# Linear layer with shared and per-sample gathered low-rank corrections

A Trainium2 kernel in raw Bass, and a series of changes to it. Each change is traced through the code, then its result is given.

The kernel computes 2,048 samples by 1,024 outputs in 16 tiles of 128 samples, taken in six groups of up to three tiles. The sync queue loads activations into `x_raw` and weight chunks into three `staging` slots; the scalar engine makes float32r high parts, the vector and gpsimd engines make the residual low parts, and the tensor engine accumulates three products of these parts in `main_ps`. For the per-sample correction, one-hot matmuls pack a group's table entries onto 128 partitions, gpsimd gathers their rows in eight chunks through three `rows` slots, the vector engine sums the weighted rows into `acc`, and a `select` matmul returns them to their samples. The last row of each table, the common matrix and the bias enter through transposes of `low`, and entries beyond 128 in a group are added by a conditional pass at the end. Explicit semaphores order all engines and slots.

## The inputs

The reference program's inputs, by name, type and shape:

~~~text
r_x: float32 [2048, 1024]
r_user_indices: int32 [2048]
r_item_indices: int32 [2048]
L0_rec_W_base: float32 [1024, 1024]
L0_rec_b_base: float32 [1024]
L0_rec_A: float32 [16, 1024]
L0_rec_B_user: float32 [1250, 1024, 16]
L0_rec_B_item: float32 [1250, 1024, 16]
L0_rec_W_common: float32 [1024, 16]
~~~

## The kernel

This version passes the check below.

~~~python
from contextlib import ExitStack
import concourse.bass as bass
from concourse import mybir
P = 128
BATCH, IN_F, OUT_F, R = 2048, 1024, 1024, 16
ROWS = 1250
TABLES = 2
KC = IN_F // P
BANK = 512
HALVES = OUT_F // BANK
TILES = BATCH // P
GT = 3
GROUPS = -(-TILES // GT)
GS = GT * P
COLS = TILES * TABLES
GC = GT * TABLES
RB = 2
CHUNKS = R // RB
CHUNK = RB * OUT_F
SLOTS = 3
WSLOTS = 3
XH = KC // 2
ABSENT = float(1 << 16)
TABLE_CHUNKS = TABLES * ROWS * CHUNKS
INFO = 2 + 2 * R
LO = 64
NL = LO + TABLES * R
NC = LO + R + 1
CH = 2 * R + 1
def tiles_of(g):
    return range(g * GT, min((g + 1) * GT, TILES))
def samples_of(g):
    return len(tiles_of(g)) * P
def rec_kernel(nc, idx, x_t, w_t, a_t, bias, common_t, table, out):
    f32, f32r, i32 = mybir.dt.float32, mybir.dt.float32r, mybir.dt.int32
    ALU, ACT, AX = mybir.AluOpType, mybir.ActivationFunctionType, mybir.AxisListType
    table_chunks = table.rearrange("n (c k) -> (n c) k", c=CHUNKS)
    ctx = ExitStack()
    with ctx:
        def sb(name, shape, dt=f32):
            return ctx.enter_context(nc.sbuf_tensor(name, shape, dt))
        def pb(name, shape):
            return ctx.enter_context(nc.psum_tensor(name, shape, f32))
        def sem(name):
            return ctx.enter_context(nc.semaphore(name))
        w_hi = sb("w_hi", [P, KC, OUT_F], f32r)
        w_lo = sb("w_lo", [P, KC, OUT_F], f32r)
        x_raw = sb("x_raw", [P, 2, XH * GS])
        x_hi = sb("x_hi", [P, 2, KC, GS], f32r)
        x_lo = sb("x_lo", [P, 2, KC, GS], f32r)
        a_raw = sb("a_raw", [P, KC, R])
        a_hl = sb("a_hl", [P, KC, 2 * R], f32r)
        last_w = sb("last_w", [NL, OUT_F], f32r)
        common_w = sb("common_w", [NC, OUT_F], f32r)
        at_sb = sb("at_sb", [2 * R, GS])
        a_part = sb("a_part", [P, GT, R])
        a_all = sb("a_all", [P, TILES, R])
        a_split = sb("a_split", [P, GT, 2, R])
        low = sb("low", [P, GT, NL + NC])
        last_t = sb("last_t", [NL, 2, GS], f32r)
        common_a = sb("common_a", [NC, 2, GS], f32r)
        idx_i = sb("idx_i", [P, COLS], i32)
        row = sb("row", [P, COLS])
        wrap = sb("wrap", [P, COLS])
        in_mask = sb("in_mask", [P, GROUPS * GC])
        last_mask = sb("last_mask", [P, COLS])
        counts = sb("counts", [P, 2, GROUPS * GC])
        first = sb("first", [P, GROUPS, GC + 1])
        place = sb("place", [P, GROUPS * GC])
        info = sb("info", [P, TILES, TABLES, INFO], f32r)
        sample = sb("sample", [P, TILES])
        count_f = sb("count_f", [P, GS])
        ident = sb("ident", [P, P])
        onehot = sb("onehot", [P, GC, P], f32r)
        entry_row = sb("entry_row", [P, 2])
        entry_sample = sb("entry_sample", [P, GROUPS])
        entry_a = sb("entry_a", [P, 2 * R])
        a_entry = sb("a_entry", [P, R])
        first_chunk = sb("first_chunk", [P, 1])
        chunk_no = sb("chunk_no", [P, CHUNKS])
        fetch = sb("fetch", [P, 2, CHUNKS], i32)
        select = sb("select", [P, 2, GS], f32r)
        rows = sb("rows", [P, SLOTS, CHUNK])
        staging = sb("staging", [P, WSLOTS, OUT_F])
        out_sb = staging[:, 0:2, :]
        acc_sb = sb("acc", [P, OUT_F])
        acc = acc_sb[:, :]
        ones, below = acc_sb[:, 0:P], acc_sb[:, P:2 * P]
        last_raw = staging[0:NL, KC % WSLOTS, :]
        common_raw = staging[0:NC, (KC + 1) % WSLOTS, :]
        acc_hi = sb("acc_hi", [P, OUT_F], f32r)
        acc_lo = sb("acc_lo", [P, OUT_F], f32r)
        longest = sb("longest", [P, 1])
        longest_i = sb("longest_i", [P, 1], i32)
        over = sb("over", [P, COLS])
        over_chunk = sb("over_chunk", [P, COLS])
        over_fetch_all = x_raw[:, 0, 0:COLS * CHUNKS].bitcast(i32).rearrange("p (c k) -> p c k", k=CHUNKS)
        over_fetch = sb("over_fetch", [P, TABLES, CHUNKS], i32)
        over_a = sb("over_a", [P, TABLES, R])
        main_ps = [pb(f"main_ps{i}", [P, OUT_F]) for i in range(GT)]
        ps_a = pb("ps_a", [P, BANK])
        ps_b = pb("ps_b", [P, BANK])
        at_ps = ps_a[0:2 * R, 0:GS]
        common_ps = ps_a[0:NC, 0:GS]
        entry_row_ps = ps_a[:, GS:GS + 2]
        entry_a_ps = ps_a[:, GS:GS + 2 * R]
        a_ps = ps_b[:, 0:GT * 2 * R].rearrange("p (t r) -> p t r", r=2 * R)
        counts_ps = ps_b[:, 0:2 * COLS]
        last_ps = ps_b[0:NL, P:P + GS]
        idx_loaded, a_loaded = sem("idx_loaded"), sem("a_loaded")
        last_loaded, common_loaded = sem("last_loaded"), sem("common_loaded")
        x_loaded = [sem(f"x_loaded{i}") for i in range(2)]
        w_loaded = [sem(f"w_loaded{i}") for i in range(WSLOTS)]
        gathered = [sem(f"gathered{i}") for i in range(SLOTS)]
        stored = [sem(f"stored{i}") for i in range(2)]
        consts_ready, ones_made = sem("consts_ready"), sem("ones_made")
        rows_cleared, common_cleared = sem("rows_cleared"), sem("common_cleared")
        a_hi_done, x_hi_done, w_hi_done = sem("a_hi_done"), sem("x_hi_done"), sem("w_hi_done")
        at_copied, low_copied, shared_hi = sem("at_copied"), sem("low_copied"), sem("shared_hi")
        info_ready, common_spread = sem("info_ready"), sem("common_spread")
        acc_hi_done, evacuated = sem("acc_hi_done"), sem("evacuated")
        x_lo_done = [sem("x_lo_done_dve"), sem("x_lo_done_pool")]
        w_lo_done = [sem("w_lo_done_dve"), sem("w_lo_done_pool")]
        dve_step, a_lo_done = sem("dve_step"), sem("a_lo_done")
        in_mask_ready, counts_taken, onehot_ready = sem("in_mask_ready"), sem("counts_taken"), sem("onehot_ready")
        entry_row_taken, entry_a_taken = sem("entry_row_taken"), sem("entry_a_taken")
        fetch_ready, select_ready = sem("fetch_ready"), sem("select_ready")
        a_taken, a_split_ready, low_ready = sem("a_taken"), sem("a_split_ready"), sem("low_ready")
        rows_used, acc_lo_done, shared_ready = sem("rows_used"), sem("acc_lo_done"), sem("shared_ready")
        longest_ready = sem("longest_ready")
        counts_done, at_done, a_done = sem("counts_done"), sem("at_done"), sem("a_done")
        entry_row_done, entry_a_done, low_t_done = sem("entry_row_done"), sem("entry_a_done"), sem("low_t_done")
        x_used, tile_done = sem("x_used"), sem("tile_done")
        over_ready, over_used = sem("over_ready"), sem("over_used")
        over_gathered = [sem(f"over_gathered{i}") for i in range(2)]
        over_stored, over_cleared, over_turn = sem("over_stored"), sem("over_cleared"), sem("over_turn")
        CONSTS = 9
        def x_half(buf, g, half):
            return buf[:, g % 2, half * XH:(half + 1) * XH, 0:samples_of(g)]
        def x_raw_half(g, half):
            n = samples_of(g)
            return x_raw[:, half, 0:XH * n].rearrange("p (k b) -> p k b", b=n)
        def wait_x_lo(eng, g, half):
            eng.wait_ge(x_lo_done[half], g + 1)
        def wait_w_lo(eng, k):
            eng.wait_ge(w_lo_done[k % 2], k // 2 + 1)
        def make_x_lo(eng, g, half):
            eng.wait_ge(x_hi_done, 2 * g + half + 1)
            eng.tensor_tensor(x_half(x_lo, g, half), x_raw_half(g, half), x_half(x_hi, g, half).bitcast(f32),
                              ALU.subtract).then_inc(x_lo_done[half], 1)
        def make_w_lo(eng, k):
            eng.wait_ge(w_hi_done, k + 1)
            eng.tensor_tensor(w_lo[:, k, :], staging[:, k % WSLOTS, :], w_hi[:, k, :].bitcast(f32),
                              ALU.subtract).then_inc(w_lo_done[k % 2], 1)
        block = ctx.enter_context(nc.Block())
        @block.sync
        def _(sp):
            def load_x(g, half):
                if g >= 1:
                    wait_x_lo(sp, g - 1, half)
                n = samples_of(g)
                at = g * KC * GS + half * XH * n
                sp.dma_start(x_raw[:, half, 0:XH * n], x_t[:, at:at + XH * n]).then_inc(x_loaded[half], 16)
            def stage_free(n):
                if n >= WSLOTS:
                    wait_w_lo(sp, n - WSLOTS)
            def load_w(k):
                stage_free(k)
                sp.dma_start(staging[:, k % WSLOTS, :], w_t[:, k, :]).then_inc(w_loaded[k % WSLOTS], 16)
            sp.dma_start(idx_i[:, :], idx).then_inc(idx_loaded, 16)
            sp.dma_start(a_raw[:, :, :], a_t).then_inc(a_loaded, 16)
            load_x(0, 0)
            load_w(0)
            load_x(0, 1)
            for k in range(1, 6):
                load_w(k)
            load_x(1, 0)
            load_x(1, 1)
            for k in range(6, KC):
                load_w(k)
            stage_free(KC)
            for part in range(3):
                for tab in range(TABLES):
                    at = (part * TABLES + tab) * R
                    sp.dma_start(last_raw[at:at + R, :],
                                 table[(tab + 1) * ROWS - 1, :].rearrange("(r o) -> r o", r=R)).then_inc(last_loaded, 16)
            stage_free(KC + 1)
            for at in (0, R, LO):
                sp.dma_start(common_raw[at:at + R, :], common_t).then_inc(common_loaded, 16)
            for at in (2 * R, LO + R):
                sp.dma_start(common_raw[at:at + 1, :], bias).then_inc(common_loaded, 16)
            for t in range(TILES):
                if t % GT == 0 and t // GT + 2 < GROUPS:
                    load_x(t // GT + 2, 0)
                    load_x(t // GT + 2, 1)
                sp.wait_ge(evacuated, t + 1)
                sp.dma_start(out[t * P:(t + 1) * P, :], out_sb[:, t % 2, :]).then_inc(stored[t % 2], 16)
            for i in range(2):
                sp.wait_ge(stored[i], 16 * (TILES // 2))
        @block.gpsimd
        def _(pool):
            pool.memset(ones, 1.0).then_inc(ones_made, 1)
            pool.memset(in_mask[:, COLS:GROUPS * GC], 0.0).then_inc(consts_ready, 1)
            pool.memset(counts[:, :, :], 0.0).then_inc(consts_ready, 1)
            pool.memset(first[:, :, 0:1], 0.0).then_inc(consts_ready, 1)
            pool.iota(count_f[:, :], pattern=[[1, GS]], base=1, channel_multiplier=0,
                      allow_small_or_imprecise_dtypes=True).then_inc(consts_ready, 1)
            pool.iota(chunk_no[:, :], pattern=[[1, CHUNKS]], base=-CHUNKS, channel_multiplier=0,
                      allow_small_or_imprecise_dtypes=True).then_inc(consts_ready, 1)
            whole = TILES // GT * GT
            pool.iota(sample[:, 0:whole], pattern=[[0, whole // GT], [P, GT]], base=1, channel_multiplier=1,
                      allow_small_or_imprecise_dtypes=True).then_inc(consts_ready, 1)
            pool.iota(sample[:, whole:TILES], pattern=[[P, TILES - whole]], base=1, channel_multiplier=1,
                      allow_small_or_imprecise_dtypes=True).then_inc(consts_ready, 1)
            pool.wait_ge(ones_made, 1)
            pool.affine_select(out=below, in_=ones, compare_op=ALU.is_gt, fill=0.0, base=0,
                               pattern=[[1, P]], channel_multiplier=-1).then_inc(consts_ready, 1)
            pool.affine_select(out=ident[:, :], in_=ones, compare_op=ALU.is_equal, fill=0.0, base=0,
                               pattern=[[1, P]], channel_multiplier=-1).then_inc(consts_ready, 1)
            for s in range(SLOTS):
                pool.memset(rows[:, s, :], 0.0).then_inc(rows_cleared, 1)
            make_x_lo(pool, 0, 1)
            make_w_lo(pool, 1)
            pool.memset(common_w[:, :].bitcast(f32), 0.0).then_inc(common_cleared, 1)
            pool.memset(low[:, :, NL:NL + NC], 0.0).then_inc(common_cleared, 1)
            pool.wait_ge(common_cleared, 2)
            for bias_row in (2 * R, LO + R):
                pool.memset(low[:, :, NL + bias_row:NL + bias_row + 1], 1.0).then_inc(common_cleared, 1)
            pool.wait_ge(rows_cleared, SLOTS)
            def gather(g, chunks):
                pool.wait_ge(fetch_ready, g + 1)
                for c in chunks:
                    n = g * CHUNKS + c
                    if n >= SLOTS:
                        pool.wait_ge(rows_used, n - SLOTS + 1)
                    pool.indirect_dma_start(
                        out=rows[:, n % SLOTS, :], out_offset=None, in_=table_chunks,
                        in_offset=bass.IndirectOffsetOnAxis(ap=fetch[:, g % 2, c:c + 1], axis=0),
                        bounds_check=TABLE_CHUNKS - 1, oob_is_err=False).then_inc(gathered[n % SLOTS], 16)
            gather(0, range(SLOTS))
            make_w_lo(pool, 3)
            make_w_lo(pool, 5)
            make_x_lo(pool, 1, 1)
            gather(0, range(SLOTS, SLOTS + 1))
            make_w_lo(pool, 7)
            gather(0, range(SLOTS + 1, CHUNKS))
            gather(1, range(SLOTS))
            make_x_lo(pool, 2, 1)
            gather(1, range(SLOTS, CHUNKS))
            for g in range(2, GROUPS):
                gather(g, range(CHUNKS))
                if g + 1 < GROUPS:
                    make_x_lo(pool, g + 1, 1)
            pool.wait_ge(longest_ready, 1)
            for i in range(2):
                pool.wait_ge(stored[i], 16 * (TILES // 2))
            last_chunk = pool.to_reg(TABLE_CHUNKS - 1)
            with pool.If(pool.value_load(longest_i[0:1, 0:1], min_val=0, max_val=GC * P) > P):
                pool.sem_inc(over_turn, 1)
                with pool.Fori(0, TILES) as t:
                    pool.wait_ge(over_ready, t + 1)
                    pool.sem_inc(over_cleared, 1)
                    for n in range(TABLES * CHUNKS):
                        if n >= 2:
                            pool.wait_ge(over_used, t * (TABLES * CHUNKS) + n - 1)
                            pool.sem_inc(over_cleared, 1)
                        pool.indirect_dma_start(
                            out=rows[:, n % 2, :], out_offset=None, in_=table_chunks,
                            in_offset=bass.IndirectOffsetOnAxis(
                                ap=over_fetch[:, n // CHUNKS, n % CHUNKS:n % CHUNKS + 1], axis=0),
                            bounds_check=last_chunk, oob_is_err=False).then_inc(over_gathered[n % 2], 16)
                    pool.wait_ge(over_used, (t + 1) * (TABLES * CHUNKS))
                    pool.sem_inc(over_cleared, 1)
                    pool.dma_start(out[bass.ds(t * P, P), :], acc, accum_op=ALU.add).then_inc(over_stored, 16)
                    pool.wait_ge(over_stored, t * 16 + 16)
                    pool.sem_inc(over_turn, 1)
        @block.scalar
        def _(act):
            def make_x_hi(g, half):
                act.wait_ge(x_loaded[half], 16 * (g + 1))
                if g >= 2:
                    act.wait_ge(x_used, g - 1)
                act.activation(x_half(x_hi, g, half), x_raw_half(g, half), ACT.Copy).then_inc(x_hi_done, 1)
            def make_w_hi(k):
                act.wait_ge(w_loaded[k % WSLOTS], 16 * (k // WSLOTS + 1))
                act.activation(w_hi[:, k, :], staging[:, k % WSLOTS, :], ACT.Copy).then_inc(w_hi_done, 1)
            def copy_at(g):
                act.wait_ge(at_done, g + 1)
                if g >= 1:
                    act.wait_ge(a_done, g)
                n = samples_of(g)
                act.activation(at_sb[:, 0:n], at_ps[:, 0:n], ACT.Copy).then_inc(at_copied, 1)
            def spread_a(g):
                act.wait_ge(a_split_ready, 2 * (g + 1))
                ts, n = tiles_of(g), len(tiles_of(g))
                split = a_split[:, 0:n, :, :].rearrange("p t s r -> p t (s r)")
                act.activation(info[:, ts[0]:ts[-1] + 1, :, 2:INFO],
                               split.unsqueeze(2).broadcast_to([P, n, TABLES, 2 * R]), ACT.Copy).then_inc(info_ready, 1)
                if g == 0:
                    act.wait_ge(common_cleared, 4)
                else:
                    act.wait_ge(low_t_done, g)
                act.activation(low[:, 0:n, NL:NL + 2 * R], split, ACT.Copy).then_inc(common_spread, 1)
                act.activation(low[:, 0:n, NL + LO:NL + LO + R], a_split[:, 0:n, 0, :], ACT.Copy).then_inc(common_spread, 1)
            def copy_low(g):
                act.wait_ge(low_t_done, g + 1)
                if g >= 2:
                    act.wait_ge(tile_done, GT * (g - 1))
                n = samples_of(g)
                act.activation(last_t[:, g % 2, 0:n], last_ps[:, 0:n], ACT.Copy).then_inc(low_copied, 1)
                act.activation(common_a[:, g % 2, 0:n], common_ps[:, 0:n], ACT.Copy).then_inc(low_copied, 1)
            def make_acc_hi(g):
                act.wait_ge(rows_used, CHUNKS * (g + 1))
                if g >= 1:
                    act.wait_ge(tile_done, GT * g)
                act.activation(acc_hi[:, :], acc, ACT.Copy).then_inc(acc_hi_done, 1)
            def evacuate(t):
                act.wait_ge(tile_done, t + 1)
                if t >= 2:
                    act.wait_ge(stored[t % 2], 16 * (t // 2))
                act.activation(out_sb[:, t % 2, :], main_ps[t % GT][:, :], ACT.Copy).then_inc(evacuated, 1)
            act.wait_ge(a_loaded, 16)
            act.activation(a_hl[:, :, 0:R], a_raw[:, :, :], ACT.Copy, scale=2.0).then_inc(a_hi_done, 1)
            make_x_hi(0, 0)
            make_w_hi(0)
            make_x_hi(0, 1)
            make_w_hi(1)
            make_w_hi(2)
            copy_at(0)
            make_w_hi(3)
            spread_a(0)
            make_w_hi(4)
            make_w_hi(5)
            make_x_hi(1, 0)
            make_x_hi(1, 1)
            copy_low(0)
            make_w_hi(6)
            make_w_hi(7)
            act.wait_ge(last_loaded, 16 * 3 * TABLES)
            act.activation(last_w[:, :], last_raw, ACT.Copy).then_inc(shared_hi, 1)
            act.wait_ge(common_loaded, 16 * 5)
            act.activation(common_w[0:CH, :], common_raw[0:CH, :], ACT.Copy).then_inc(shared_hi, 1)
            act.activation(common_w[LO:NC, :], common_raw[LO:NC, :], ACT.Copy).then_inc(shared_hi, 1)
            copy_at(1)
            make_acc_hi(0)
            evacuate(0)
            spread_a(1)
            evacuate(1)
            evacuate(2)
            copy_low(1)
            make_x_hi(2, 0)
            make_x_hi(2, 1)
            copy_at(2)
            make_acc_hi(1)
            evacuate(3)
            evacuate(4)
            spread_a(2)
            copy_low(2)
            for g in range(2, GROUPS):
                t, more = g * GT, g + 1 < GROUPS
                if more:
                    make_x_hi(g + 1, 0)
                    make_x_hi(g + 1, 1)
                    copy_at(g + 1)
                evacuate(t - 1)
                make_acc_hi(g)
                if more:
                    spread_a(g + 1)
                evacuate(t)
                if more:
                    copy_low(g + 1)
                    evacuate(t + 1)
        @block.vector
        def _(dve):
            steps = [0]
            def link(ins):
                steps[0] += 1
                ins.then_inc(dve_step, 1)
                dve.wait_ge(dve_step, steps[0])
            def take_a(g):
                ts, n = tiles_of(g), len(tiles_of(g))
                t0, t1 = ts[0], ts[-1] + 1
                dve.wait_ge(a_done, g + 1)
                link(dve.tensor_copy(a_part[:, 0:n, :], a_ps[:, 0:n, 0:R]))
                dve.tensor_tensor(a_all[:, t0:t1, :], a_part[:, 0:n, :], a_ps[:, 0:n, R:2 * R],
                                  ALU.add).then_inc(a_taken, 1)
                dve.wait_ge(a_taken, g + 1)
                if g >= 1:
                    dve.wait_ge(common_spread, 2 * g)
                dve.tensor_copy(a_split[:, 0:n, 0, :].bitcast(f32r), a_all[:, t0:t1, :]).then_inc(a_split_ready, 1)
                dve.wait_ge(a_split_ready, 2 * g + 1)
                dve.tensor_tensor(a_split[:, 0:n, 1, :].bitcast(f32r), a_all[:, t0:t1, :], a_split[:, 0:n, 0, :],
                                  ALU.subtract).then_inc(a_split_ready, 1)
                dve.wait_ge(a_split_ready, 2 * (g + 1))
                if g >= 1:
                    dve.wait_ge(low_t_done, g)
                both = [P, n, TABLES, R]
                mask = last_mask[:, t0 * TABLES:t1 * TABLES].rearrange("p (t u) -> p t u", u=TABLES)
                mask = mask.unsqueeze(3).broadcast_to(both)
                for part, which in enumerate((0, 1, 0)):
                    masked = low[:, 0:n, part * TABLES * R:(part + 1) * TABLES * R]
                    dve.tensor_tensor(masked.rearrange("p t (u r) -> p t u r", u=TABLES),
                                      a_split[:, 0:n, which, :].unsqueeze(2).broadcast_to(both), mask,
                                      ALU.mult).then_inc(low_ready, 1)
            def make_onehot(g):
                if g >= 1:
                    dve.wait_ge(entry_a_done, g)
                n = len(tiles_of(g)) * TABLES
                dve.tensor_tensor(onehot[:, 0:n, :], count_f[:, 0:P].unsqueeze(1).broadcast_to([P, n, P]),
                                  place[:, g * GC:g * GC + n].unsqueeze(2).broadcast_to([P, n, P]),
                                  ALU.is_equal).then_inc(onehot_ready, 1)
            def take_rows(g):
                dve.wait_ge(entry_row_done, g + 1)
                dve.tensor_copy(entry_row[:, :], entry_row_ps).then_inc(entry_row_taken, 1)
                dve.wait_ge(entry_row_taken, g + 1)
                link(dve.tensor_copy(entry_sample[:, g:g + 1], entry_row[:, 0:1]))
                link(dve.tensor_scalar(first_chunk[:, :], entry_row[:, 1:2], 0.0, ABSENT, ALU.is_equal, ALU.mult))
                link(dve.tensor_scalar(first_chunk[:, :], first_chunk[:, :], entry_row[:, 1:2], float(CHUNKS),
                                       ALU.add, ALU.mult))
                dve.tensor_scalar(fetch[:, g % 2, :], chunk_no[:, :], first_chunk[:, 0:1], None,
                                  ALU.add).then_inc(fetch_ready, 1)
            def take_entries(g):
                dve.wait_ge(entry_a_done, g + 1)
                dve.tensor_copy(entry_a[:, :], entry_a_ps).then_inc(entry_a_taken, 1)
                dve.wait_ge(entry_a_taken, g + 1)
                link(dve.tensor_tensor(a_entry[:, :], entry_a[:, 0:R], entry_a[:, R:2 * R], ALU.add))
                if g >= 2:
                    dve.wait_ge(tile_done, GT * (g - 1))
                n = samples_of(g)
                dve.tensor_scalar(select[:, g % 2, 0:n], count_f[:, 0:n], entry_sample[:, g:g + 1], None,
                                  ALU.is_equal).then_inc(select_ready, 1)
            def multiply_rows(rows_r, a_r, start):
                if start:
                    return dve.tensor_scalar(acc, rows_r, a_r, None, ALU.mult)
                return dve.scalar_tensor_tensor(acc, rows_r, a_r, acc, ALU.mult, ALU.add)
            def row_products(g, chunks):
                for c in chunks:
                    n = g * CHUNKS + c
                    dve.wait_ge(gathered[n % SLOTS], 16 * (n // SLOTS + 1))
                    for j in range(RB):
                        r = c * RB + j
                        ins = multiply_rows(rows[:, n % SLOTS, j * OUT_F:(j + 1) * OUT_F], a_entry[:, r:r + 1], r == 0)
                        if j < RB - 1:
                            link(ins)
                    ins.then_inc(rows_used, 1)
                    dve.wait_ge(rows_used, n + 1)
            def make_acc_lo(g):
                if g >= 1:
                    dve.wait_ge(tile_done, GT * g)
                dve.wait_ge(acc_hi_done, g + 1)
                dve.tensor_tensor(acc_lo[:, :], acc, acc_hi[:, :].bitcast(f32), ALU.subtract).then_inc(acc_lo_done, 1)
                dve.wait_ge(acc_lo_done, g + 1)
            dve.wait_ge(a_hi_done, 1)
            dve.scalar_tensor_tensor(a_hl[:, :, R:2 * R], a_raw[:, :, :], 2.0, a_hl[:, :, 0:R].bitcast(f32),
                                     ALU.mult, ALU.subtract).then_inc(a_lo_done, 1)
            dve.wait_ge(idx_loaded, 16)
            link(dve.tensor_copy(row[:, :], idx_i[:, :]))
            link(dve.tensor_scalar(wrap[:, :], row[:, :], 0.0, float(ROWS), ALU.is_lt, ALU.mult))
            link(dve.tensor_tensor(row[:, :], row[:, :], wrap[:, :], ALU.add))
            link(dve.tensor_scalar(row[:, :], row[:, :], 0.0, float(ROWS - 1), ALU.max, ALU.min))
            dve.wait_ge(consts_ready, CONSTS)
            dve.tensor_scalar(in_mask[:, 0:COLS], row[:, :], float(ROWS - 1), None, ALU.is_lt).then_inc(in_mask_ready, 1)
            make_x_lo(dve, 0, 0)
            make_w_lo(dve, 0)
            link(dve.tensor_scalar(last_mask[:, :], row[:, :], float(ROWS - 1), None, ALU.is_ge))
            row_v = row[:, :].rearrange("p (t u) -> p t u", u=TABLES)
            for tab in range(TABLES):
                link(dve.tensor_scalar(row_v[:, :, tab], row_v[:, :, tab], float(tab * ROWS + 1), None, ALU.add))
            link(dve.tensor_copy(info[:, :, :, 1], row_v))
            link(dve.tensor_copy(info[:, :, :, 0], sample[:, :].unsqueeze(2).broadcast_to([P, TILES, TABLES])))
            dve.wait_ge(counts_done, 1)
            dve.tensor_copy(counts[:, :, 0:COLS], counts_ps.rearrange("p (s c) -> p s c", s=2)).then_inc(counts_taken, 1)
            dve.wait_ge(counts_taken, 1)
            total = counts[:, 1, :].rearrange("p (g j) -> p g j", j=GC)
            for j in range(GC):
                link(dve.tensor_tensor(first[:, :, j + 1], first[:, :, j], total[:, :, j], ALU.add))
            place_v = place[:, :].rearrange("p (g j) -> p g j", j=GC)
            link(dve.tensor_tensor(place_v, counts[:, 0, :].rearrange("p (g j) -> p g j", j=GC),
                                   first[:, :, 0:GC], ALU.add))
            dve.wait_ge(in_mask_ready, 1)
            link(dve.scalar_tensor_tensor(place[:, :], place[:, :], 1.0, in_mask[:, :], ALU.add, ALU.mult))
            make_onehot(0)
            make_w_lo(dve, 2)
            take_rows(0)
            take_a(0)
            make_w_lo(dve, 4)
            take_entries(0)
            make_onehot(1)
            row_products(0, range(0, 2))
            make_w_lo(dve, 6)
            make_x_lo(dve, 1, 0)
            row_products(0, range(2, 5))
            take_rows(1)
            row_products(0, range(5, CHUNKS))
            dve.wait_ge(shared_hi, 3)
            dve.tensor_tensor(last_w[LO:NL, :], last_raw[LO:NL, :], last_w[LO:NL, :].bitcast(f32),
                              ALU.subtract).then_inc(shared_ready, 1)
            dve.tensor_tensor(common_w[LO:NC, :], common_raw[LO:NC, :], common_w[LO:NC, :].bitcast(f32),
                              ALU.subtract).then_inc(shared_ready, 1)
            make_acc_lo(0)
            take_a(1)
            take_entries(1)
            make_onehot(2)
            row_products(1, range(0, 4))
            take_rows(2)
            make_x_lo(dve, 2, 0)
            row_products(1, range(4, CHUNKS))
            make_acc_lo(1)
            take_a(2)
            take_entries(2)
            for g in range(2, GROUPS):
                more = g + 1 < GROUPS
                if more:
                    make_onehot(g + 1)
                row_products(g, range(0, 4))
                if more:
                    take_rows(g + 1)
                row_products(g, range(4, CHUNKS))
                if more:
                    make_x_lo(dve, g + 1, 0)
                    take_a(g + 1)
                make_acc_lo(g)
                if more:
                    take_entries(g + 1)
            link(dve.tensor_reduce(longest[:, :], first[:, :, GC], axis=AX.X, op=ALU.max))
            dve.tensor_copy(longest_i[:, :], longest[:, :]).then_inc(longest_ready, 1)
            dve.wait_ge(longest_ready, 1)
            with dve.If(dve.value_load(longest_i[0:1, 0:1], min_val=0, max_val=GC * P) > P):
                link(dve.tensor_scalar(over[:, :], place[:, 0:COLS], float(P), None, ALU.is_gt))
                link(dve.tensor_scalar(over_chunk[:, :], over[:, :], -ABSENT, ABSENT, ALU.mult, ALU.add))
                link(dve.tensor_tensor(over_chunk[:, :], over_chunk[:, :], row[:, :], ALU.add))
                link(dve.tensor_scalar(over_chunk[:, :], over_chunk[:, :], float(CHUNKS), None, ALU.mult))
                link(dve.tensor_tensor(over_fetch_all[:, :, :],
                                       over_chunk[:, :].unsqueeze(2).broadcast_to([P, COLS, CHUNKS]),
                                       chunk_no[:, :].unsqueeze(1).broadcast_to([P, COLS, CHUNKS]), ALU.add))
                with dve.Fori(0, TILES) as t:
                    before = steps[0]
                    per_turn = TABLES + TABLES * (R - CHUNKS)
                    def turn_link(ins, n):
                        ins.then_inc(dve_step, 1)
                        dve.wait_ge(dve_step, t * per_turn + (before + n))
                    dve.wait_ge(over_turn, t + 1)
                    for tab in range(TABLES):
                        turn_link(dve.tensor_scalar(over_a[:, tab, :], a_all[:, bass.ds(t, 1), :].squeeze(1),
                                                    over[:, bass.ds(t * TABLES + tab, 1)], None, ALU.mult), tab + 1)
                    dve.tensor_copy(over_fetch[:, :, :],
                                    over_fetch_all[:, bass.ds(t * TABLES, TABLES), :]).then_inc(over_ready, 1)
                    links = TABLES
                    for n in range(TABLES * CHUNKS):
                        tab, c = divmod(n, CHUNKS)
                        dve.wait_ge(over_gathered[n % 2], t * (16 * TABLES * CHUNKS // 2) + 16 * (n // 2 + 1))
                        for j in range(RB):
                            r = c * RB + j
                            ins = multiply_rows(rows[:, n % 2, j * OUT_F:(j + 1) * OUT_F], over_a[:, tab, r:r + 1],
                                                n == 0 and j == 0)
                            if j < RB - 1:
                                links += 1
                                turn_link(ins, links)
                        ins.then_inc(over_used, 1)
                        dve.wait_ge(over_used, t * (TABLES * CHUNKS) + n + 1)
        @block.tensor
        def _(pe):
            def rank_a(g):
                wait_x_lo(pe, g, 0)
                wait_x_lo(pe, g, 1)
                pe.wait_ge(entry_row_taken, g + 1)
                if g >= 1:
                    pe.wait_ge(low_copied, 2 * g)
                n = samples_of(g)
                for k in range(KC):
                    pe.matmul(at_ps[:, 0:n], a_hl[:, k, :], x_hi[:, g % 2, k, 0:n], start=(k == 0), stop=False)
                    last = pe.matmul(at_ps[0:R, 0:n], a_hl[:, k, 0:R], x_lo[:, g % 2, k, 0:n], start=False,
                                     stop=(k == KC - 1))
                last.then_inc(at_done, 1)
            def transpose_a(g):
                pe.wait_ge(at_copied, g + 1)
                if g == 0:
                    pe.wait_ge(counts_taken, 1)
                else:
                    pe.wait_ge(low_copied, 2 * g)
                for j in range(len(tiles_of(g))):
                    last = pe.transpose(a_ps[:, j, :], at_sb[:, j * P:(j + 1) * P], ident[0:2 * R, 0:2 * R])
                last.then_inc(a_done, 1)
            def pack_rows(g):
                pe.wait_ge(onehot_ready, g + 1)
                if g >= 1:
                    pe.wait_ge(low_copied, 2 * g)
                cols = [(t, tab) for t in tiles_of(g) for tab in range(TABLES)]
                for c, (t, tab) in enumerate(cols):
                    last = pe.matmul(entry_row_ps, onehot[:, c, :], info[:, t, tab, 0:2], start=(c == 0),
                                     stop=(c == len(cols) - 1))
                last.then_inc(entry_row_done, 1)
            def pack_a(g):
                pe.wait_ge(info_ready, g + 1)
                pe.wait_ge(at_copied, g + 1)
                cols = [(t, tab) for t in tiles_of(g) for tab in range(TABLES)]
                for c, (t, tab) in enumerate(cols):
                    last = pe.matmul(entry_a_ps, onehot[:, c, :], info[:, t, tab, 2:INFO], start=(c == 0),
                                     stop=(c == len(cols) - 1))
                last.then_inc(entry_a_done, 1)
            def transpose_low(g):
                pe.wait_ge(low_ready, 3 * (g + 1))
                pe.wait_ge(common_spread, 2 * (g + 1))
                pe.wait_ge(entry_a_taken, g + 1)
                for j in range(len(tiles_of(g))):
                    to = slice(j * P, (j + 1) * P)
                    pe.transpose(last_ps[:, to], low[:, j, 0:NL], ident[:, :])
                    last = pe.transpose(common_ps[:, to], low[:, j, NL:NL + NC], ident[:, :])
                last.then_inc(low_t_done, 1)
            def base_step(t, half, k):
                g, j = divmod(t, GT)
                to = main_ps[t % GT][:, half * BANK:(half + 1) * BANK]
                b, o = slice(j * P, (j + 1) * P), slice(half * BANK, (half + 1) * BANK)
                pe.matmul(to, x_hi[:, g % 2, k, b], w_hi[:, k, o], start=(k == 0), stop=False)
                pe.matmul(to, x_hi[:, g % 2, k, b], w_lo[:, k, o], start=False, stop=False)
                return pe.matmul(to, x_lo[:, g % 2, k, b], w_hi[:, k, o], start=False, stop=False)
            def base(t, half):
                g = t // GT
                wait_x_lo(pe, g, 0)
                wait_x_lo(pe, g, 1)
                pe.wait_ge(evacuated, t - GT + 1)
                for k in range(KC):
                    last = base_step(t, half, k)
                if half == HALVES - 1 and t == tiles_of(g)[-1]:
                    last.then_inc(x_used, 1)
            def finish(t):
                g, j = divmod(t, GT)
                b = slice(j * P, (j + 1) * P)
                pe.wait_ge(shared_ready, 2)
                pe.wait_ge(low_copied, 2 * (g + 1))
                for half in range(HALVES):
                    o = slice(half * BANK, (half + 1) * BANK)
                    pe.matmul(main_ps[t % GT][:, o], last_t[:, g % 2, b], last_w[:, o], start=False, stop=False)
                    pe.matmul(main_ps[t % GT][:, o], common_a[:, g % 2, b], common_w[:, o], start=False, stop=False)
                pe.wait_ge(select_ready, g + 1)
                pe.wait_ge(acc_lo_done, g + 1)
                for half in range(HALVES):
                    o = slice(half * BANK, (half + 1) * BANK)
                    pe.matmul(main_ps[t % GT][:, o], select[:, g % 2, b], acc_hi[:, o], start=False, stop=False)
                    last = pe.matmul(main_ps[t % GT][:, o], select[:, g % 2, b], acc_lo[:, o], start=False, stop=True)
                last.then_inc(tile_done, 1)
            pe.wait_ge(consts_ready, CONSTS)
            pe.wait_ge(ones_made, 1)
            pe.wait_ge(in_mask_ready, 1)
            pe.matmul(counts_ps[:, 0:COLS], below, in_mask[:, 0:COLS], start=True, stop=True)
            pe.matmul(counts_ps[:, COLS:2 * COLS], ones, in_mask[:, 0:COLS], start=True,
                      stop=True).then_inc(counts_done, 1)
            for k in range(KC):
                wait_x_lo(pe, 0, k // XH)
                wait_w_lo(pe, k)
                for t in tiles_of(0):
                    for half in range(HALVES):
                        last = base_step(t, half, k)
                if k == KC - 1:
                    last.then_inc(x_used, 1)
                if k == 0:
                    pack_rows(0)
                elif k == 1:
                    pe.wait_ge(a_lo_done, 1)
                    rank_a(0)
                elif k == 2:
                    transpose_a(0)
                elif k == 3:
                    pack_a(0)
                elif k == 4:
                    transpose_low(0)
                elif k == 5:
                    pack_rows(1)
                elif k == 6:
                    rank_a(1)
            finish(0)
            transpose_a(1)
            base(3, 0)
            finish(1)
            pack_a(1)
            base(3, 1)
            finish(2)
            transpose_low(1)
            base(4, 0)
            pack_rows(2)
            base(4, 1)
            rank_a(2)
            base(5, 0)
            transpose_a(2)
            base(5, 1)
            finish(3)
            finish(4)
            pack_a(2)
            transpose_low(2)
            pack_rows(3)
            for g in range(2, GROUPS):
                t, more = g * GT, g + 1 < GROUPS
                base(t, 0)
                base(t, 1)
                if more:
                    rank_a(g + 1)
                finish(t - 1)
                if more:
                    transpose_a(g + 1)
                    base(t + 1, 0)
                    pack_a(g + 1)
                    base(t + 1, 1)
                finish(t)
                if more:
                    transpose_low(g + 1)
                    base(t + 2, 0)
                    if g + 2 < GROUPS:
                        pack_rows(g + 2)
                    base(t + 2, 1)
                    finish(t + 1)
def kernel(**inputs):
    import numpy as np
    import concourse.bacc as bacc
    from concourse.bass_utils import run_bass_kernel_spmd
    a = {k: np.asarray(v) for k, v in inputs.items()}
    idx = np.stack([a["r_user_indices"].reshape(TILES, P), a["r_item_indices"].reshape(TILES, P)], axis=-1)
    x = a["r_x"].reshape(BATCH, KC, P).transpose(2, 1, 0)
    x_t = np.concatenate([x[:, :, g * GS:g * GS + samples_of(g)].reshape(P, -1) for g in range(GROUPS)], axis=1)
    tables = np.concatenate([a["L0_rec_B_user"], a["L0_rec_B_item"]], axis=0).transpose(0, 2, 1)
    arrays = {
        "idx": idx.transpose(1, 0, 2).reshape(P, COLS),
        "x_t": x_t,
        "w_t": a["L0_rec_W_base"].reshape(OUT_F, KC, P).transpose(2, 1, 0),
        "a_t": a["L0_rec_A"].reshape(R, KC, P).transpose(2, 1, 0),
        "bias": a["L0_rec_b_base"].reshape(1, OUT_F),
        "common_t": a["L0_rec_W_common"].T,
        "table": tables.reshape(TABLES * ROWS, R * OUT_F),
    }
    arrays = {k: np.ascontiguousarray(v) for k, v in arrays.items()}
    nc = bacc.Bacc("TRN2", target_bir_lowering=False, num_devices=1)
    args = [nc.dram_tensor(k, v.shape, mybir.dt.from_np(v.dtype), kind="ExternalInput").ap() for k, v in arrays.items()]
    args.append(nc.dram_tensor("out", (BATCH, OUT_F), mybir.dt.float32, kind="ExternalOutput").ap())
    rec_kernel(nc, *args)
    return run_bass_kernel_spmd(nc, [arrays], core_ids=[0]).results[0]["out"]
~~~

## The check

Each version is built for the chip and then run in the instruction-level simulator with its race detector on. The run must end, and the outputs must be finite and agree with the reference within bounds. A version can fail by a data race (a PSUM bank conflict among them), a semaphore race, a deadlock, NaN or inf, wrong values, a read of memory that it has not written, or a refusal by the build. The simulator fills memory that was never written with NaN and refuses most reads of bytes that still belong to an earlier tile.

## Change 1, to the kernel above

This one passes the check and is taken as given; a later change starts from it.

~~~diff
--- before.py
+++ after.py
@@ -642,8 +642,8 @@
             pe.wait_ge(consts_ready, CONSTS)
             pe.wait_ge(ones_made, 1)
             pe.wait_ge(in_mask_ready, 1)
-            pe.matmul(counts_ps[:, 0:COLS], below, in_mask[:, 0:COLS], start=True, stop=True)
-            pe.matmul(counts_ps[:, COLS:2 * COLS], ones, in_mask[:, 0:COLS], start=True,
+            pe.matmul(counts_ps[:, 0:COLS], below[:, :], in_mask[:, 0:COLS], start=True, stop=True)
+            pe.matmul(counts_ps[:, COLS:2 * COLS], ones[:, :], in_mask[:, 0:COLS], start=True,
                       stop=True).then_inc(counts_done, 1)
             for k in range(KC):
                 wait_x_lo(pe, 0, k // XH)
~~~

## Change 2, on top of change 1

~~~diff
--- before.py
+++ after.py
@@ -70,6 +70,8 @@
         info = sb("info", [P, TILES, TABLES, INFO], f32r)
         sample = sb("sample", [P, TILES])
         count_f = sb("count_f", [P, GS])
+        below = sb("below", [P, P])
+        ones = sb("ones", [P, P])
         ident = sb("ident", [P, P])
         onehot = sb("onehot", [P, GC, P], f32r)
         entry_row = sb("entry_row", [P, 2])
@@ -213,9 +215,9 @@
             pool.iota(sample[:, whole:TILES], pattern=[[P, TILES - whole]], base=1, channel_multiplier=1,
                       allow_small_or_imprecise_dtypes=True).then_inc(consts_ready, 1)
             pool.wait_ge(ones_made, 1)
-            pool.affine_select(out=below, in_=ones, compare_op=ALU.is_gt, fill=0.0, base=0,
+            pool.affine_select(out=below[:, :], in_=ones[:, :], compare_op=ALU.is_gt, fill=0.0, base=0,
                                pattern=[[1, P]], channel_multiplier=-1).then_inc(consts_ready, 1)
-            pool.affine_select(out=ident[:, :], in_=ones, compare_op=ALU.is_equal, fill=0.0, base=0,
+            pool.affine_select(out=ident[:, :], in_=ones[:, :], compare_op=ALU.is_equal, fill=0.0, base=0,
                                pattern=[[1, P]], channel_multiplier=-1).then_inc(consts_ready, 1)
             for s in range(SLOTS):
                 pool.memset(rows[:, s, :], 0.0).then_inc(rows_cleared, 1)
~~~

Two `[P, P]` SBUF tensors named `below` and `ones` are allocated before `ident`, and both `affine_select` calls index those names with `[:, :]`. Two things are to be checked: whether the extra 1 KiB per partition fits in SBUF beside every other buffer, and whether all uses of `ones` and `below` reach the same storage given the later assignment from `acc_sb`.

Per partition, the version it starts from allocates 65,536 bytes for `w_hi` and `w_lo`, 61,440 for `x_raw`, `x_hi` and `x_lo`, 24,576 for `rows`, 12,288 for `staging`, 12,288 for `acc`, `acc_hi` and `acc_lo`, and 35,968 for the rest, each tensor rounded up to 32 bytes. That is 212,096. The Trainium skill's SBUF page leaves 224 KiB less 16 KiB of descriptor scratch, 212,992 bytes at most, so at most 896 are free. The two new tensors take 128 × 4 = 512 bytes each, 1,024 together. Once `over` is placed the total stands at 212,800. Even if the build keeps nothing else, 192 bytes remain, and `over_chunk` (128), `over_fetch` (64) and `over_a` (128) need 320.

The line `ones, below = acc_sb[:, 0:P], acc_sb[:, P:2 * P]` runs after both new `sb` calls and before any engine function, so every use reaches `acc_sb` and the storage agrees. Rebinding the names frees nothing, because `ctx.enter_context` holds both tensors. SBUF runs out in the tail that opens with `over_chunk`.

Verdict: the build refuses it.

Result: the version was refused by the build.

~~~text
AssertionError: ran out of SBUF while allocating tensor over_chunk (dt.float32[128, 32]); need 128B, have 32B (base=229312, top=229344)
  line 735, in kernel: rec_kernel(nc, *args)
  line 98, in rec_kernel: over_chunk = sb("over_chunk", [P, COLS])
  line 41, in sb: return ctx.enter_context(nc.sbuf_tensor(name, shape, dt))
~~~

## Change 3, to the kernel above

~~~diff
--- before.py
+++ after.py
@@ -172,12 +172,10 @@
             load_x(0, 0)
             load_w(0)
             load_x(0, 1)
-            for k in range(1, 6):
+            for k in range(1, KC):
                 load_w(k)
             load_x(1, 0)
             load_x(1, 1)
-            for k in range(6, KC):
-                load_w(k)
             stage_free(KC)
             for part in range(3):
                 for tab in range(TABLES):
@@ -330,12 +328,12 @@
             make_w_hi(3)
             spread_a(0)
             make_w_hi(4)
+            copy_low(0)
             make_w_hi(5)
+            make_w_hi(6)
+            make_w_hi(7)
             make_x_hi(1, 0)
             make_x_hi(1, 1)
-            copy_low(0)
-            make_w_hi(6)
-            make_w_hi(7)
             act.wait_ge(last_loaded, 16 * 3 * TABLES)
             act.activation(last_w[:, :], last_raw, ACT.Copy).then_inc(shared_hi, 1)
             act.wait_ge(common_loaded, 16 * 5)
@@ -345,11 +343,11 @@
             make_acc_hi(0)
             evacuate(0)
             spread_a(1)
+            make_x_hi(2, 0)
+            make_x_hi(2, 1)
             evacuate(1)
             evacuate(2)
             copy_low(1)
-            make_x_hi(2, 0)
-            make_x_hi(2, 1)
             copy_at(2)
             make_acc_hi(1)
             evacuate(3)
@@ -488,10 +486,10 @@
             make_onehot(1)
             row_products(0, range(0, 2))
             make_w_lo(dve, 6)
+            row_products(0, range(2, 4))
+            take_rows(1)
             make_x_lo(dve, 1, 0)
-            row_products(0, range(2, 5))
-            take_rows(1)
-            row_products(0, range(5, CHUNKS))
+            row_products(0, range(4, CHUNKS))
             dve.wait_ge(shared_hi, 3)
             dve.tensor_tensor(last_w[LO:NL, :], last_raw[LO:NL, :], last_w[LO:NL, :].bitcast(f32),
                               ALU.subtract).then_inc(shared_ready, 1)
@@ -502,8 +500,8 @@
             take_entries(1)
             make_onehot(2)
             row_products(1, range(0, 4))
+            make_x_lo(dve, 2, 0)
             take_rows(2)
-            make_x_lo(dve, 2, 0)
             row_products(1, range(4, CHUNKS))
             make_acc_lo(1)
             take_a(2)
@@ -515,9 +513,11 @@
                 row_products(g, range(0, 4))
                 if more:
                     take_rows(g + 1)
-                row_products(g, range(4, CHUNKS))
+                row_products(g, range(4, CHUNKS - 1))
                 if more:
                     make_x_lo(dve, g + 1, 0)
+                row_products(g, range(CHUNKS - 1, CHUNKS))
+                if more:
                     take_a(g + 1)
                 make_acc_lo(g)
                 if more:
@@ -645,29 +645,30 @@
             pe.matmul(counts_ps[:, 0:COLS], below, in_mask[:, 0:COLS], start=True, stop=True)
             pe.matmul(counts_ps[:, COLS:2 * COLS], ones, in_mask[:, 0:COLS], start=True,
                       stop=True).then_inc(counts_done, 1)
-            for k in range(KC):
+            def first_group(k, tiles):
                 wait_x_lo(pe, 0, k // XH)
                 wait_w_lo(pe, k)
-                for t in tiles_of(0):
+                for t in tiles:
                     for half in range(HALVES):
                         last = base_step(t, half, k)
-                if k == KC - 1:
-                    last.then_inc(x_used, 1)
-                if k == 0:
-                    pack_rows(0)
-                elif k == 1:
-                    pe.wait_ge(a_lo_done, 1)
-                    rank_a(0)
-                elif k == 2:
-                    transpose_a(0)
-                elif k == 3:
-                    pack_a(0)
-                elif k == 4:
-                    transpose_low(0)
-                elif k == 5:
-                    pack_rows(1)
-                elif k == 6:
-                    rank_a(1)
+                return last
+            first_group(0, range(0, 3))
+            pack_rows(0)
+            pe.wait_ge(a_lo_done, 1)
+            rank_a(0)
+            first_group(1, range(0, 1))
+            transpose_a(0)
+            first_group(1, range(1, 3))
+            pack_a(0)
+            first_group(2, range(0, 3))
+            transpose_low(0)
+            first_group(3, range(0, 3))
+            first_group(4, range(0, 3))
+            pack_rows(1)
+            first_group(5, range(0, 3))
+            first_group(6, range(0, 3))
+            rank_a(1)
+            first_group(7, range(0, 3)).then_inc(x_used, 1)
             finish(0)
             transpose_a(1)
             base(3, 0)
~~~

The change reorders loads, splits, row products and first-group matmuls across the sync, scalar, vector and tensor queues. Two things are to be checked: whether `make_x_lo(pool, 1, 1)`, ahead of `gather` chunk 3, waits on nothing that needs that chunk, and whether `transpose_low(0)`, now before `first_group(3, ...)`, has `low_ready`, `common_spread` and `entry_a_taken` reachable without later tensor work.

`make_x_lo(pool, 1, 1)` waits for `x_hi_done` at 4, which `make_x_hi(1, 1)` supplies. On the scalar queue that call now follows `copy_low(0)` and `make_w_hi(5)` to `make_w_hi(7)`. `load_w(6)` waits for the split of chunk 3, made earlier on the gpsimd queue; `load_w(7)` waits for that of chunk 4, which the vector queue makes before any `row_products`; `load_x(1, 1)` waits for `x_lo_done[1]` at 1. None of these reads gathered chunk 3, which itself needs `rows_used` at 1.

`copy_low(0)` needs `transpose_low(0)`. In front of that on the tensor queue stand `rank_a(0)`, `transpose_a(0)` and `pack_a(0)`, so `take_a(0)` can bring `low_ready` to 3 and `spread_a(0)` `common_spread` to 2. `take_entries(0)` follows `make_w_lo(dve, 4)`, which needs `w_hi_done` at 5; `make_w_hi(4)` precedes `copy_low(0)`, and `load_w(4)` waits only for chunk 1's split. Nothing here needs `first_group(3, ...)`.

The earlier `make_x_hi(2, 0)` and `make_x_hi(2, 1)` still wait for `x_used` at 1, set by the last matmul of `first_group(7, ...)`, behind every matmul that reads group 0's `x_hi`. `make_x_lo(dve, 2, 0)`, now ahead of `take_rows(2)`, needs the first of them, and no scalar call up to it waits for `take_rows(2)`. `take_rows(1)`, now ahead of `make_x_lo(dve, 1, 0)`, needs `pack_rows(1)`, which precedes `rank_a(1)`, the first tensor work to wait for that split. In the loop, `make_x_hi(g + 1, 0)` precedes `make_acc_hi(g)`, so it does not wait for the row product that now follows `make_x_lo(dve, g + 1, 0)`.

Verdict: it passes the check.

Result: the version passed the check.

## Change 4, on top of change 3

~~~diff
--- before.py
+++ after.py
@@ -238,10 +238,11 @@
             gather(0, range(SLOTS))
             make_w_lo(pool, 3)
             make_w_lo(pool, 5)
-            make_x_lo(pool, 1, 1)
             gather(0, range(SLOTS, SLOTS + 1))
             make_w_lo(pool, 7)
-            gather(0, range(SLOTS + 1, CHUNKS))
+            gather(0, range(SLOTS + 1, SLOTS + 2))
+            make_x_lo(pool, 1, 1)
+            gather(0, range(SLOTS + 2, CHUNKS))
             gather(1, range(SLOTS))
             make_x_lo(pool, 2, 1)
             gather(1, range(SLOTS, CHUNKS))
~~~

On the gpsimd queue, `make_x_lo(pool, 1, 1)` moves behind `make_w_lo(pool, 7)` and the gather of chunk 4 of group 0. Two things are to be checked: whether the `rows_used` and `w_hi_done` waits now ahead of it can be met without `x_lo_done[1]` reaching 2, and whether chunks 5 onward, now behind it, are needed by nothing its `x_hi_done` wait depends on.

Ahead of the moved call now stand chunk 3, which waits for `rows_used` at 1, `make_w_lo(pool, 7)`, which waits for `w_hi_done` at 8, and chunk 4, which waits for `rows_used` at 2. `row_products(0, range(0, 2))` supplies both row counts from chunks 0 and 1, already gathered. `make_w_hi(7)` precedes `make_x_hi(1, 0)` on the scalar queue, and `load_w(7)` waits only for chunk 4's split. The waiters for `x_lo_done[1]` at 2 are `load_x(2, 1)`, `rank_a(1)` and `base`. The first follows every `load_w`; the others follow `transpose_low(0)` and `pack_a(0)`. So nothing ahead depends on that count.

The moved call waits for `x_hi_done` at 4. `make_x_hi(1, 1)` needs `load_x(1, 1)`, which waits for `x_lo_done[1]` at 1, and earlier scalar work that waits for no gather behind the moved call. Chunks 5 to 7 are read in `row_products(0, range(4, CHUNKS))`; the first scalar wait on them is `make_acc_hi(0)`, after `make_x_hi(1, 1)`. Meanwhile `load_x(2, 1)` does not overwrite that half of `x_raw` until this split is counted.

Verdict: it passes the check.

Result: the version passed the check.
